# A change to a kernel

A Trainium2 kernel in raw Bass. Each change is traced through the code before it is run; then its result is given, and at the end why.

## The inputs

From the reference program:

~~~python
kernel_name = 'mk_prb_d1_jaxref_r8_756402'
_drawn_inputs = setup_inputs
def setup_inputs(seed: int=0):
    np.random.seed(seed)
    _w = jnp.asarray
    def _L0_attn_setup():
        import jax, jax.numpy as jnp
        import numpy as np
        HEADS = 16
        KV_HEADS = 8
        DIMS = 64
        IN_DIMS = 128
        B, S = (2, 256)
        def rope(x):
            seq_len, dim = (x.shape[-2], x.shape[-1])
            thetas = 1.0 / 1250 ** (jnp.arange(0, dim, 2) / dim)
            ang = jnp.arange(1, seq_len + 1)[:, None] * thetas[None, :]
            cos, sin = (jnp.cos(ang), jnp.sin(ang))
            xe, xo = (x[..., ::2], x[..., 1::2])
            real = xe * cos - xo * sin
            imag = xe * sin + xo * cos
            return jnp.stack([real, imag], axis=-1).reshape(x.shape)
        key = jax.random.key(seed)
        k1, k2, k3, k4, k5 = jax.random.split(key, 5)
        q = jax.random.normal(k1, (B, S, IN_DIMS), dtype=jnp.float32)
        sd = 1.0 / np.sqrt(IN_DIMS)
        Wq = jax.random.normal(k2, (IN_DIMS, HEADS * DIMS), dtype=jnp.float32) * sd
        Wk = jax.random.normal(k3, (IN_DIMS, KV_HEADS * DIMS), dtype=jnp.float32) * sd
        Wv = jax.random.normal(k4, (IN_DIMS, KV_HEADS * DIMS), dtype=jnp.float32) * sd
        Wo = jax.random.normal(k5, (HEADS * DIMS, IN_DIMS), dtype=jnp.float32) / np.sqrt(HEADS * DIMS)
        return {'q': q, 'Wq': Wq, 'Wk': Wk, 'Wv': Wv, 'Wo': Wo}
    _L0_attn_in = _L0_attn_setup()
    def _L0_ffn_setup():
        import jax, jax.numpy as jnp
        import numpy as np
        DIM = 128
        HIDDEN = 384
        SCALE = 1.0 / 127.0
        def _dequant(w_int, dtype):
            return w_int.astype(dtype) * jnp.asarray(SCALE, dtype)
        key = jax.random.key(seed)
        k_x, k_g, k_u, k_d = jax.random.split(key, 4)
        x = jax.random.normal(k_x, (4, 256, DIM), dtype=jnp.float32)
        w_gate = jax.random.randint(k_g, (HIDDEN, DIM), -127, 128, dtype=jnp.int32)
        w_up = jax.random.randint(k_u, (HIDDEN, DIM), -127, 128, dtype=jnp.int32)
        w_down = jax.random.randint(k_d, (DIM, HIDDEN), -127, 128, dtype=jnp.int32)
        return {'x': x, 'w_gate': w_gate, 'w_up': w_up, 'w_down': w_down}
    _L0_ffn_in = _L0_ffn_setup()
    _d = {'L0_attn_q': _L0_attn_in['q'], 'L0_attn_Wq': _L0_attn_in['Wq'], 'L0_attn_Wk': _L0_attn_in['Wk'], 'L0_attn_Wv': _L0_attn_in['Wv'], 'L0_attn_Wo': _L0_attn_in['Wo'], 'L0_ffn_w_gate': _L0_ffn_in['w_gate'], 'L0_ffn_w_up': _L0_ffn_in['w_up'], 'L0_ffn_w_down': _L0_ffn_in['w_down']}
    _x0 = _d['L0_attn_q']
    _d['L0_attn_q'] = jax.random.normal(jax.random.fold_in(jax.random.key(seed), 1), (4, 1024, 128), dtype=_x0.dtype)
    del _x0
    return _d
def setup_inputs(seed=0):
    import zlib
    import numpy as np
    out = dict(_drawn_inputs(seed))
    spreads = {}
    factors = {'L0_attn_Wq': 8.0, 'L0_attn_Wk': 8.0, 'L0_attn_Wv': 8.0, 'L0_attn_Wo': 8.0}
    for name, (base, spread) in spreads.items():
        noise = np.random.default_rng([zlib.crc32(name.encode()), seed]).standard_normal(out[name].shape)
        drawn = base * np.exp(spread * noise) if base else spread * noise
        out[name] = jnp.asarray(drawn.astype(out[name].dtype))
    for name, factor in factors.items():
        out[name] = (out[name] * factor).astype(out[name].dtype)
    return out
~~~

## The kernel

This version passes the check below. Parts that the changes do not touch are left out, as marked.

~~~python
import numpy as np
import concourse.bass as bass
from concourse import mybir
from contextlib import ExitStack
B, S, D = 4, 1024, 128
HEADS, DIMS = 16, 64
E = DIMS // 2
HG = 4
G = HEADS // HG
STEPS = B * G
UNITS = 2 * STEPS
HALF = S // 2
KT = S // 128
QT = HALF // 128
HID = 384
HT = HID // 128
NT = B * S // 128
SPLIT_K = 3 * E
SCORE_K = SPLIT_K + 2
RING = 4
EPS = 1e-5
TILES = HG * QT
PACKS = 2 * 13
UNITS_B = UNITS // B
CHUNKS = B * S // HALF
# ... lines 26 to 34 stand in the diff
    ["", "m pv", "", "m den_last m den_sum"],
    ["", "m pv", "", "m m"],
    ["", "m pv", "", "m transpose_den m"],
    ["", "m pv", "", "transpose_inv"],
    ["", "q0 pv", "", "q1 transpose_max"],
# ... lines 40 to 43 left out
EXP_OF = [n for h in range(HG) for n, heads in enumerate(EXPS) if h in heads]
# ... lines 45 to 47 left out
def build(nc, x, tables, w_qkv, wo_even, wo_odd, w_gu, w_down, ident_in, out):
# ... lines 49 to 51 left out
    NB = NW // 128
    xT_dram = nc.dram_tensor("xT_scratch", (128, 2, B * S), F32, kind="Internal").ap()
    w_dram = nc.dram_tensor("w_scratch", (128, G, 2, NW), F32, kind="Internal").ap()
    y_dram = nc.dram_tensor("y_scratch", (128, NT, D), F32, kind="Internal").ap()
    ctx = ExitStack()
    with ctx:
        def keep(name, shape, dt=F32, scope=ctx):
            return scope.enter_context(nc.sbuf_tensor(name, shape, dt))
        def sem(name):
            return ctx.enter_context(nc.semaphore(name))
        ident = keep("ident", [128, 128])
        ones = keep("ones", [128, E])
        w_stage = keep("w_stage", [128, 2, NB, 128], F32R)
        x_stage = keep("x_stage", [128, 2, S], F32R)
        table = keep("table", [128, 2, 4, HALF])
        rope = keep("rope", [128, 4, HALF])
        qk_stage = keep("qk_stage", [128, 4, 2, HALF], F32R)
        v_stage = keep("v_stage", [128, KT, 128])
        v_sb = [keep(f"v{n}", [128, KT, 128]) for n in range(2)]
        wo_sum = keep("wo_sum", [128, G, D])
        wo_stage = [keep(f"wo_stage{n}", [128, D]) for n in range(2)]
        row_max = keep("row_max", [128, TILES])
        max_hl = keep("max_hl", [128, 2, TILES])
        max_rows = keep("max_rows", [2 * TILES, 128])
        o_raw = keep("o_raw", [128, HALF])
        den = keep("den", [128, HALF])
        den_inv = keep("den_inv", [128, QT, HG])
        y_part = keep("y_part", [128, HALF])
        o_norm = keep("o_norm", [128, HALF])
        y_acc = keep("y_acc", [128, KT, D])
        wgu = keep("wgu", [128, 2, 2 * HT, 128], F32R)
        wdn = keep("wdn", [128, HT, D])
        qk_pack = [None, None]
        with ExitStack() as early:
            w_raw = keep("w_raw", [128, G, NB, 128], F32, early)
            wgu_int = keep("wgu_int", [128, 2 * HT, 128], I32, early)
            wdn_int = keep("wdn_int", [128, HT, D], I32, early)
        qk_pack[0] = keep("qk_pack0", [128, 2, 2, HG, HALF], F32R)
        with ExitStack() as early:
            w_split = keep("w_split", [128, G, 2, NB, 128], F32R, early)
            hidden = keep("hidden", [128, HT, HALF], F32, early)
            silu = keep("silu", [128, 2, HALF], F32, early)
            stats = keep("stats", [128, NT, 6], F32, early)
            mean_var = keep("mean_var", [128, NT, 2], F32, early)
            rstd = keep("rstd", [128, 4, NT], F32, early)
        qk_pack[1] = keep("qk_pack1", [128, 2, 2, HG, HALF], F32R)
        with ExitStack() as early:
            xT_hl = keep("xT_hl", [128, 2, B * S], F32R, early)
        prob = keep("prob", [128, RING, HG, HALF])
# ... lines 101 to 107 stand in the diff
        y_ffn = [o_raw, y_part, o_norm, den]
        bank_o = ctx.enter_context(nc.psum_tensor("bank_o", [128, 512], F32))
# ... lines 110 to 119 stand in the diff
        w_hi, w_lo, filled, gu_f, gu_hi, gu_lo, wo_done = (sem("w_hi"), sem("w_lo"), sem("filled"), sem("gu_f"),
                                                          sem("gu_hi"), sem("gu_lo"), sem("wo_done"))
        gate_ready, up_ready, silu_done, hid_done = sem("gate_ready"), sem("up_ready"), sem("silu_done"), sem("hid_done")
        down_ready, down_read, yf_done, rstd_done = sem("down_ready"), sem("down_read"), sem("yf_done"), sem("rstd_done")
        proj_ready, rope_read, rope_done, hi_done, lo_done, v_staged = (sem("proj_ready"), sem("rope_read"),
            sem("rope_done"), sem("hi_done"), sem("lo_done"), sem("v_staged"))
        max_ready, max_read, max_hi, max_lo, maxT_ready, maxT_read = (sem("max_ready"), sem("max_read"),
            sem("max_hi"), sem("max_lo"), sem("maxT_ready"), sem("maxT_read"))
        score_ready, prob_ready, pv_done, pair_done, sum_done, den_ready = (sem("score_ready"),
            sem("prob_ready"), sem("pv_done"), sem("pair_done"), sem("sum_done"), sem("den_ready"))
        o_read, den_read, denT_ready, inv_done, inv_spread, inv_ready = (sem("o_read"), sem("den_read"),
            sem("denT_ready"), sem("inv_done"), sem("inv_spread"), sem("inv_ready"))
        o_done, y_ready, y_read, y_added = sem("o_done"), sem("y_ready"), sem("y_read"), sem("y_added")
        block = ctx.enter_context(nc.Block())
        def at_least(eng, s, n):
            if isinstance(n, int) and n <= 0:
                return
            eng.wait_ge(s, n)
        def is_first(u):
            return isinstance(u, int) and u == 0
# ... lines 140 to 144 left out
        def is_second(u):
            return isinstance(u, int) and u <= 1
        def capped(n, most):
            return min(n, most) if isinstance(n, int) else n
        @block.sync
        def _(sp):
            sp.dma_start(x_all[:, 0:KT, :], x[0].rearrange("(n p) d -> p n d", p=128)).then_inc(x0_in, 16)
            sp.dma_start(ident[:], ident_in).then_inc(w_in, 16)
# ... lines 153 to 161 stand in the diff
                sp.dma_start(w_stage[:].bitcast(F32).rearrange("p a c m -> p a (c m)"),
                             w_dram[:, bass.ds(g, 1), :, :].rearrange("p g a n -> p (g a) n")).then_inc(wx_in, 16)
                sp.dma_start(x_stage[:].bitcast(F32), xT_dram[:, :, bass.ds(b * S, S)]).then_inc(wx_in, 16)
# ... lines 165 to 201 stand in the diff
                sp.dma_start(out[bass.ds(b, 1)].rearrange("b (n p) d -> p (b n) d", p=128), y_acc[:]).then_inc(out_done, 16)
            def step(s, b, g, last_pair):
                n = g % 2
                if not (last_pair and n == 1):
                    at_least(sp, pv_done, 16 * s)
                if not last_pair:
# ... lines 208 to 210 left out
                    load_wx(nxt % G, b + nxt // G)
                    load_tables(nxt % G)
                if not (last_pair and n == 1):
                    sp.wait_ge(lo_done, 4 * s + 6)
                    sp.wait_ge(v_staged, 2 * s + 3)
                    pack_half(1 - n, 0)
                sp.dma_start(wo_stage[n][:], wo_sum[:, g, :]).then_inc(wo_in, 16)
                if not (last_pair and n == 1):
                    sp.wait_ge(v_staged, 2 * s + 4)
                    sp.wait_ge(lo_done, 4 * s + 8)
                    pack_half(1 - n, 1)
                pack_max(2 * s + 1, n, 1)
                if g == 0 and not (isinstance(b, int) and b == 0):
# ... lines 224 to 226 left out
                    sp.dma_start(y_acc[:], y_dram[:, bass.ds(b * KT, KT), :]).then_inc(y_in, 16)
                if not (last_pair and n == 1):
                    pack_max(2 * s + 2, 1 - n, 0)
            def batch(b, last):
                for g in range(G):
                    step(4 * b + g, b, g, last and g >= G - 2)
            batch(0, False)
            with sp.Fori(1, B - 1) as b:
                batch(b, False)
            batch(B - 1, True)
            sp.wait_ge(y_added, UNITS)
            store_out(B - 1)
            sp.wait_ge(out_done, 16 * B)
        @block.tensor
        def _(pe):
            mm = nc.tensor.matmul
            def project(c, w, t, s, w_from=w_stage, x_from=x_stage):
                cols = slice(t * HALF, (t + 1) * HALF)
                if w_from is w_stage:
                    pe.wait_ge(wx_in, 32 * (s - 1))
                at_least(pe, rope_read, 4 * w + c - 3)
                for n, (a, r) in enumerate(((0, 0), (1, 0), (0, 1))):
                    last = mm(scores[:, c, :], w_from[:, a, c, :], x_from[:, r, cols], start=n == 0, stop=n == 2)
                last.then_inc(proj_ready, 1)
            def project_v(w, t, w_from=w_stage, x_from=x_stage):
                for j in range(QT):
                    at = t * HALF + j * 128
                    for n, (a, r) in enumerate(((0, 0), (1, 0), (0, 1))):
                        last = mm(bank_m[:, j * 128:(j + 1) * 128], x_from[:, r, at:at + 128], w_from[:, a, 4, :],
                                  start=n == 0, stop=n == 2)
                last.then_inc(proj_ready, 1)
            def max_tile(v, m, n, t, places=2):
                at_least(pe, max_read, TILES * v + m + 1 - places)
                h = m // QT
                for c in range(2):
                    last = mm(scores[:, 2 * (m % places) + c, :], qk_pack[n][0:SPLIT_K, 0, t, h, (m % QT) * 128:(m % QT + 1) * 128],
                              qk_pack[n][0:SPLIT_K, 1, c, h, :], start=True, stop=True)
                last.then_inc(max_ready, 1)
            def transpose_max(v):
                pe.wait_ge(max_lo, v + 1)
                if is_first(v):
                    pe.wait_ge(hid_done, FF)
                nc.tensor.transpose(bank_m[0:2 * TILES, 0:128], max_hl[:].rearrange("p a m -> p (a m)"), ident[:]).then_inc(maxT_ready, 1)
            def pv(u, kt, n):
                pe.wait_ge(prob_ready, NE * (KT * u + kt + 1))
                if kt == 0:
                    at_least(pe, o_read, u)
                for h in range(HG):
                    last = mm(bank_o[h * E:(h + 1) * E, :], v_sb[n][:, kt, h * E:(h + 1) * E], prob[:, kt % RING, h, :],
                              start=kt == 0, stop=kt == KT - 1)
                last.then_inc(pv_done, 1)
            def denominators(u, t, z):
                if z == 0:
                    at_least(pe, y_read, u)
                    pe.wait_ge(v_staged, capped(u + 5, UNITS))
                else:
                    pe.wait_ge(sum_done, 5 * u + 5)
                part = prob_sum[:, t] if z == 1 else prob[:, (KT - 1) % RING]
                for h in range(HG):
                    last = mm(bank_m[h * E:(h + 1) * E, :], ones[:], part[:, h, :], start=z == 0, stop=z == 1)
                if z == 1:
                    last.then_inc(den_ready, 1)
            def transpose_den(u):
                pe.wait_ge(den_read, u + 1)
                for j in range(QT):
                    last = nc.tensor.transpose(bank_m[:, j * 128:(j + 1) * 128], den[:, j * 128:(j + 1) * 128], ident[:])
                last.then_inc(denT_ready, 1)
            def transpose_inv(u):
                pe.wait_ge(inv_spread, u + 1)
                for j in range(QT):
                    last = nc.tensor.transpose(bank_m[:, j * 128:(j + 1) * 128], den[:, j * 128:(j + 1) * 128], ident[:])
                last.then_inc(inv_ready, 1)
            def project_out(u, n, s):
                pe.wait_ge(o_done, u + 1)
                pe.wait_ge(wo_in, 16 * (s + 1))
                pe.wait_ge(v_staged, capped(u + 6, UNITS))
                for j in range(QT):
                    last = mm(bank_m[:, j * D:(j + 1) * D], o_norm[:, j * 128:(j + 1) * 128], wo_stage[n][:], start=True, stop=True)
# ... lines 305 to 315 stand in the diff
                    project(c, w, w % 2, w // 2, w_split[:, w // 2], xT_hl)
            def project_v_early(w):
                at_least(pe, v_staged, w)
                project_v(w, w % 2, w_split[:, w // 2], xT_hl)
            pe.wait_ge(w_in, 32)
            for n in range(2):
                transpose_x(n)
            pe.wait_ge(xT_hi, 2)
# ... lines 324 to 331 stand in the diff
            gate_bank = [bank_o, bank_s[:, 0, :]]
            up_bank = [bank_m, bank_s[:, 1, :]]
            down_bank = scores[:, 3, :]
            def down(n):
                pe.wait_ge(hid_done, n + 1)
                if n % HT == 0:
                    at_least(pe, down_read, n // HT)
                for j in range(QT):
# ... lines 340 to 346 stand in the diff
                pe.wait_ge(xT_lo, n // HT + 1)
                for k, (dst, q) in enumerate(((gate_bank[n % 2], n % HT), (up_bank[n % 2], HT + n % HT))):
                    if k == 0:
                        at_least(pe, silu_done, n - 1)
                    else:
                        at_least(pe, hid_done, n - 1)
                        pe.wait_ge(v_staged, half + 1)
                    for z, (a, r) in enumerate(((0, 0), (1, 0), (0, 1))):
# ... lines 355 to 363 stand in the diff
                if n > 0:
# ... lines 365 to 383 stand in the diff
                u, s = 4 * i + 2 * j + t, 2 * i + j
                v, w = u + 1, u + 4
                v_n, v_t = (j, 1) if t == 0 else (1 - j, 0)
                do_max = not (last_pair and j == 1 and t == 1)
                tiles = iter(range(TILES))
                def between_scores(what):
                    if what == "m" and do_max:
                        m = next(tiles)
                        if m < 2:
                            pe.wait_ge(rope_read, capped(4 * u + 14 + 2 * m, 4 * UNITS))
# ... lines 394 to 404 left out
                    elif what == "transpose_max" and do_max:
                        at_least(pe, o_done, u)
                        transpose_max(v)
                    elif what in ("q0", "q1", "q2", "q3") and not last_pair:
                        if what == "q0":
                            pe.wait_ge(max_read, TILES * (v + 1))
                        project(int(what[1]), w, t, s + 2)
                    elif what == "v" and not last_pair:
                        pe.wait_ge(maxT_read, v + 1)
                        project_v(w, t)
                pe.wait_ge(max_packed, 16 * u + 16)
# ... lines 416 to 422 stand in the diff
                        mm(bank_s[:, h % 2, :],
                           qk_pack[j][0:SCORE_K, 1, kt // QT, h, (kt % QT) * 128:(kt % QT + 1) * 128],
                           qk_pack[j][0:SCORE_K, 0, t, h, :], start=True, stop=True).then_inc(score_ready, 1)
                        for what in PLAN[kt][h].split():
# ... lines 427 to 430 left out
                            elif not is_first(u):
                                pv(u - 1, KT - 1, j if t == 1 else 1 - j)
# ... lines 433 to 437 left out
            pv(UNITS - 1, KT - 1, 1)
            project_out(UNITS - 2, 1, STEPS - 1)
            denominators(UNITS - 1, 1, 0)
            denominators(UNITS - 1, 1, 1)
            transpose_den(UNITS - 1)
            transpose_inv(UNITS - 1)
            project_out(UNITS - 1, 1, STEPS - 1)
# ... lines 445 to 457 stand in the diff
                at_least(act, max_packed, 16 * v)
                nc.scalar.copy(max_rows[:], bank_m[0:2 * TILES, 0:128]).then_inc(maxT_read, 1)
            def root(k):
                act.wait_ge(var_done, k + 1)
                A(rstd[:, 1, GROUPS[k]], rstd[:, 0, GROUPS[k]], ACT.Sqrt).then_inc(sqrt_done, 1)
            def round_w(g):
                nc.scalar.copy(w_split[:, g, 0], w_raw[:, g]).then_inc(w_hi, 1)
            def round_x(n):
                act.wait_ge(xT_ready, n + 1)
                nc.scalar.copy(xT_hl[:, 0, n * 512:(n + 1) * 512], where[n][:, :]).then_inc(xT_hi, 1)
            root(0)
            act.wait_ge(w_in, 32)
            round_w(0)
            for n in range(2):
                round_x(n)
            act.wait_ge(gu_f, 1)
# ... lines 474 to 483 stand in the diff
                if c < 2:
                    act.wait_ge(gu_lo, 1)
                    to = y_acc[:, c * QT:(c + 1) * QT, :].rearrange("p n d -> p (n d)")
                else:
                    act.wait_ge(wo_done, 1)
# ... lines 489 to 491 left out
                nc.scalar.copy(to, scores[:, 3, :]).then_inc(down_read, 1)
            for n in range(FF):
                act.wait_ge(gate_ready, n + 1)
                at_least(act, hid_done, n - 1)
                A(silu[:, n % 2, :], gate_bank[n % 2][:, :], ACT.Silu).then_inc(silu_done, 1)
# ... lines 497 to 507 stand in the diff
            read_maxT(0)
            read_down(CHUNKS - 1)
            def read_o(u):
                act.wait_ge(pv_done, 8 * u + 8)
                at_least(act, o_done, u)
                nc.scalar.copy(o_raw[:], bank_o[:]).then_inc(o_read, 1)
            def read_den(u):
                act.wait_ge(den_ready, u + 1)
                at_least(act, inv_ready, u)
                nc.scalar.copy(den[:], bank_m[:]).then_inc(den_read, 1)
            def read_y(u):
                act.wait_ge(y_ready, u + 1)
                at_least(act, y_added, u)
                nc.scalar.copy(y_part[:], bank_m[:]).then_inc(y_read, 1)
            def slot(i, j, t, last_pair):
# ... lines 523 to 525 left out
                for kt in range(KT):
# ... lines 527 to 533 left out
                    for n, heads in enumerate(EXPS):
                        h = heads[0]
                        act.wait_ge(score_ready, 32 * u + 4 * kt + heads[-1] + 1)
                        A(prob[:, kt % RING, h:heads[-1] + 1, :], bank_s[:, h % 2:heads[-1] % 2 + 1, :], ACT.Exp).then_inc(prob_ready, 1)
                        for what in AFTER_EXP.get((kt, n), "").split():
                            if what == "o" and not first:
                                read_o(u - 1)
                            if what == "v" and not first and staged:
                                stage_v(u + 3, 1 - t, s + 1 + t)
                            if what == "q" and staged:
                                round_hi(0, u + 3, 1 - t, s + 1 + t)
                            if what == "k" and staged:
                                round_hi(1, u + 3, 1 - t, s + 1 + t)
                            if what == "y" and not is_second(u):
                                read_y(u - 2)
                            if what == "den" and not first:
                                read_den(u - 1)
                            if what == "max" and not (last_pair and j == 1 and t == 1):
                                read_maxT(u + 1)
            def body(i, last_pair):
# ... lines 554 to 559 stand in the diff
            read_den(UNITS - 1)
            read_y(UNITS - 1)
        @block.vector
        def _(dve):
            V = nc.vector
            def rotate(w, t, s, pair_of=None):
                at_least(dve, lo_done, 2 * w)
                dve.wait_ge(table_in, 16 * (s + 1))
                for c in range(4):
                    if pair_of is not None and c == PAIR_AFTER:
                        pair_sum(pair_of)
                    dve.wait_ge(proj_ready, 5 * w + c + 1)
                    V.tensor_tensor(rope[:, c, :], scores[:, c, :], table[:, t, c, :], ALU.mult).then_inc(rope_read, 1)
                for k in range(2):
                    dve.wait_ge(rope_read, 4 * w + 2 * k + 2)
                    V.tensor_tensor(rope[:, 2 * k, :], rope[:, 2 * k, :], rope[:, 2 * k + 1, :], ALU.add).then_inc(rope_done, 1)
            def reduce_tile(v, m, places=2):
                dve.wait_ge(max_ready, TILES * v + m + 1)
                at = 2 * (m % places)
                V.tensor_reduce(row_max[:, m:m + 1], scores[:, at:at + 2, :].rearrange("p c k -> p (c k)"),
                                axis=AX.X, op=ALU.max).then_inc(max_read, 1)
            def split_max(v):
                dve.wait_ge(max_read, TILES * v + TILES)
                at_least(dve, maxT_ready, v)
                V.tensor_copy(max_hl[:, 0, :].bitcast(F32R), row_max[:]).then_inc(max_hi, 1)
                dve.wait_ge(max_hi, v + 1)
                V.tensor_tensor(max_hl[:, 1, :], row_max[:], max_hl[:, 0, :], ALU.subtract).then_inc(max_lo, 1)
            V.memset(ones[:], 1.0).then_inc(filled, 1)
            def statistics(k):
                tiles = GROUPS[k]
                for n in range(tiles.start, tiles.stop):
                    V.bn_stats(stats[:, n, :], x_all[:, n, :]).then_inc(stats_done, 1)
                for n in range(tiles.start, tiles.stop):
                    dve.wait_ge(stats_done, n + 1)
                    V.bn_aggr(mean_var[:, n, :], stats[:, n, :]).then_inc(aggr_done, 1)
                dve.wait_ge(aggr_done, tiles.stop)
                V.tensor_scalar(rstd[:, 0, tiles], mean_var[:, tiles, 1], EPS, None, ALU.add).then_inc(var_done, 1)
                dve.wait_ge(sqrt_done, k + 1)
                V.reciprocal(rstd[:, 2, tiles], rstd[:, 1, tiles]).then_inc(newton, 1)
                dve.wait_ge(newton, 4 * k + 1)
                V.tensor_tensor(rstd[:, 3, tiles], rstd[:, 2, tiles], rstd[:, 2, tiles], ALU.mult).then_inc(newton, 1)
                dve.wait_ge(newton, 4 * k + 2)
                V.tensor_tensor(rstd[:, 1, tiles], rstd[:, 3, tiles], rstd[:, 0, tiles], ALU.mult).then_inc(newton, 1)
                dve.wait_ge(newton, 4 * k + 3)
# ... lines 604 to 615 stand in the diff
                V.tensor_tensor(w_split[:, g, 1], w_raw[:, g], w_split[:, g, 0].bitcast(F32), ALU.subtract).then_inc(w_lo, 1)
            def low_x(n):
                dve.wait_ge(xT_hi, n + 1)
                V.tensor_tensor(xT_hl[:, 1, n * 512:(n + 1) * 512], where[n][:, :],
                                xT_hl[:, 0, n * 512:(n + 1) * 512].bitcast(F32), ALU.subtract).then_inc(xT_lo, 1)
# ... lines 621 to 626 stand in the diff
            dve.wait_ge(ffn_in, 32)
            V.tensor_scalar(wgu_f, wgu_int[:], SCALE, None, ALU.mult).then_inc(gu_f, 1)
# ... lines 629 to 637 stand in the diff
                dve.wait_ge(silu_done, n + 1)
                dve.wait_ge(up_ready, n + 1)
                at_least(dve, down_ready, n + 1 - HT)
                V.tensor_tensor(hidden[:, n % HT, :], silu[:, n % 2, :], up_bank[n % 2][:, :], ALU.mult).then_inc(hid_done, 1)
                for _ in range(TILES_AT.get(n, 0)):
                    reduce_tile(0, tile, 1)
                    tile += 1
                if n in PROJECT_AT:
                    rotate(PROJECT_AT[n], PROJECT_AT[n] % 2, PROJECT_AT[n] // 2)
# ... lines 647 to 659 stand in the diff
                dve.wait_ge(pv_done, 8 * u + 5)
                V.tensor_tensor(prob[:, 4 % RING], prob[:, 4 % RING], prob[:, 5 % RING], ALU.add).then_inc(pair_done, 1)
            def invert(u):
                dve.wait_ge(denT_ready, u + 1)
                V.reciprocal(den_inv[:], bank_m[:].rearrange("p (j h e) -> p j h e", j=QT, h=HG)[:, :, :, 0]).then_inc(inv_done, 1)
                dve.wait_ge(inv_done, u + 1)
                V.tensor_copy(den[:].rearrange("p (j h e) -> p j h e", j=QT, h=HG),
                              den_inv[:].unsqueeze(3).to_broadcast([128, QT, HG, E])).then_inc(inv_spread, 1)
            def normalise(u):
                dve.wait_ge(inv_ready, u + 1)
                dve.wait_ge(o_read, u + 1)
                at_least(dve, y_ready, u)
                V.tensor_tensor(o_norm[:], o_raw[:], bank_m[:], ALU.mult).then_inc(o_done, 1)
            def slot(i, j, t, last_pair):
                u = 4 * i + 2 * j + t
                do_max = not (last_pair and j == 1 and t == 1)
                if do_max:
                    for m in range(TILES):
# ... lines 678 to 687 left out
                if not last_pair:
                    rotate(u + 4, t, 2 * i + j + 2, u)
# ... lines 690 to 696 left out
        @block.gpsimd
        def _(pool):
            TT = nc.gpsimd.tensor_tensor
            def split_lo(w, t):
# ... lines 701 to 708 stand in the diff
            pool.wait_ge(lo_done, 4)
            nc.gpsimd.memset(qk_pack[0][SPLIT_K:SCORE_K, 1].bitcast(F32), -1.0).then_inc(filled, 1)
            pool.wait_ge(filled, 2)
            def add_x(c):
                pool.wait_ge(down_read, c + 1)
                to = y_acc[:, c * QT:(c + 1) * QT, :].rearrange("p n d -> p (n d)") if c < 2 else y_ffn[c % 4][:]
                done = TT(to, to, x_all[:, c * QT:(c + 1) * QT, :].rearrange("p n d -> p (n d)"), ALU.add)
                if c < 2:
                    done.then_inc(y_in, 8)
                else:
                    done.then_inc(yf_done, 1)
            for c in range(CHUNKS):
                if c == 4:
                    split_lo(2, 0)
# ... lines 723 to 725 left out
            pool.wait_ge(down_ready, FF)
            pool.wait_ge(yf_done, CHUNKS - 2)
            nc.gpsimd.memset(qk_pack[1][SPLIT_K:SCORE_K, 1].bitcast(F32), -1.0).then_inc(filled, 1)
            pool.wait_ge(filled, 3)
            def add_probs(u, t):
                at_least(pool, den_ready, u - 1)
                pool.wait_ge(prob_ready, NE * (KT * u + 2))
                TT(prob_sum[:, t], prob[:, 0], prob[:, 1], ALU.add).then_inc(sum_done, 1)
                for n, kt in enumerate((2, 3, 4, 6)):
                    if kt == 4:
                        pool.wait_ge(pair_done, u + 1)
                    else:
                        pool.wait_ge(prob_ready, NE * (KT * u + kt + 1))
                    pool.wait_ge(sum_done, 5 * u + n + 1)
                    TT(prob_sum[:, t], prob_sum[:, t], prob[:, kt % RING], ALU.add).then_inc(sum_done, 1)
            def add_out(u, t, b):
                pool.wait_ge(y_read, u + 1)
                pool.wait_ge(y_in, 16 * b + 16)
                at_least(pool, y_added, u)
                y = y_acc[:, t * QT:(t + 1) * QT, :].rearrange("p n d -> p (n d)")
                TT(y, y_part[:], y, ALU.add).then_inc(y_added, 1)
            def slot(i, j, t, last_pair):
                u = 4 * i + 2 * j + t
                if not (last_pair and (j, t) != (0, 0)):
                    split_lo(u + 3, 1 - t)
# ... lines 751 to 758 left out
            add_out(UNITS - 2, 0, B - 1)
            add_out(UNITS - 1, 1, B - 1)
_INPUTS = ["x", "tables", "w_qkv", "wo_even", "wo_odd", "w_gu", "w_down", "ident_in"]
def _tables():
    f = np.float32
    def angles(dim):
        e = np.arange(0, dim, 2).astype(f) / f(dim)
        theta = f(1.0) / (np.float64(1250.0) ** e.astype(np.float64)).astype(f)
        a = (np.arange(1, S + 1).astype(f)[None, :] * theta[:, None]).astype(np.float64)
        return np.cos(a).astype(f), np.sin(a).astype(f)
    qc, qs = angles(HEADS * DIMS)
    kc, ks = angles(HEADS * E)
    p = _order().reshape(G, 128)
    half = f(0.5)
    sign = np.where(p % 2 == 0, f(-1), f(1))[:, :, None]
    t = np.stack([(qc + qs)[p] * half, (qc - qs)[p] * half, kc[p // 2], ks[p // 2] * sign], axis=2)
    t = t.reshape(G, 128, 4, 2, HALF).transpose(0, 1, 3, 2, 4)
    return np.ascontiguousarray(t.astype(f))
def _order():
    return (np.arange(HEADS)[:, None] * E + np.concatenate([np.arange(0, E, 2), np.arange(1, E, 2)])[None, :]).reshape(-1)
def kernel(**inputs):
# ... lines 780 to 784 left out
    swapped = p.reshape(HEADS, 2, E // 2)[:, ::-1].reshape(-1)
    cols = [wq[:, 2 * p], wq[:, 2 * p + 1], wk[:, p], wk[:, swapped], wv]
    w_qkv = np.stack([c.reshape(D, G, 128) for c in cols], axis=2).transpose(1, 0, 2, 3).reshape(G, D, 5 * 128)
    pairs = wo.reshape(G, 128, 2, D)
    gu = np.concatenate([np.asarray(inputs["L0_ffn_w_gate"]), np.asarray(inputs["L0_ffn_w_up"])], axis=0)
    arrays = {
        "x": x,
        "tables": _tables(),
# ... lines 793 to 795 left out
        "w_gu": np.ascontiguousarray(gu.T.reshape(D, 2 * HT, 128)),
        "w_down": np.ascontiguousarray(np.asarray(inputs["L0_ffn_w_down"]).T.reshape(HT, 128, D).transpose(1, 0, 2)),
# ... lines 798 to 801 left out
    out = nc.dram_tensor("out", (B, S, D), mybir.dt.float32, kind="ExternalOutput").ap()
# ... lines 803 to 805 left out
~~~

## The check

Each version is built for the chip and then run in the instruction-level simulator with its race detector on. The run must end, and the outputs must be finite and agree with the reference within bounds. A version can fail by a data race, a semaphore race, a deadlock, NaN or inf, wrong values, a read of memory that it has not written, or a refusal by the build. The simulator fills memory that was never written with NaN and refuses most reads of bytes that still belong to an earlier tile.

## Change 1, to the kernel above

~~~diff
--- before.py
+++ after.py
@@ -26,9 +26,9 @@
 FF = CHUNKS * HT
 SCALE = float(np.float32(1.0 / 127.0))
 GROUPS = [slice(0, KT), slice(KT, NT)]
-TILES_AT = {n: 2 if n in (19, 21) else 1 for n in range(10, FF)}
-PROJECT_AT = {3: 1, 12: 2, 18: 3}
-TRANSPOSE_AT = {2: 1, 6: 2, 9: 3}
+TILES_AT = {n: 1 for n in range(6, 6 + TILES)}
+PROJECT_AT = {12: 2, 18: 3}
+TRANSPOSE_AT = {HT * c - 2: c for c in range(2, CHUNKS)}
 PLAN = [
     ["", "m pv", "", "m m"],
     ["", "m pv", "", "m project_out m"],
@@ -101,7 +101,7 @@
         with ExitStack() as early:
             x_all = keep("x_all", [128, NT, D], F32, early)
         prob_sum = keep("prob_sum", [128, 2, HG, HALF])
-        xn = [v_sb[b % 2] for b in range(B)]
+        xn = [v_sb[min(c // 2, 1)][:, c % 2 * QT:(c % 2 + 1) * QT, :] for c in range(CHUNKS)]
         wgu_f = y_acc[:, 0:2 * HT, :]
         wo_e = o_norm[:].rearrange("p (g d) -> p g d", g=G)
         wo_o = den[:].rearrange("p (g d) -> p g d", g=G)
@@ -110,10 +110,12 @@
         bank_m = ctx.enter_context(nc.psum_tensor("bank_m", [128, 512], F32))
         bank_s = ctx.enter_context(nc.psum_tensor("bank_s", [128, 2, 512], F32))
         scores = ctx.enter_context(nc.psum_tensor("scores", [128, 4, 512], F32))
-        where = [bank_o, bank_s[:, 0, :]] + 3 * [scores[:, 1, :], scores[:, 2, :]]
+        where = [bank_o, bank_s[:, 0, :]] + (CHUNKS - 2) * [scores[:, 2, :]]
         x0_in, x_in, w_in, ffn_in, wo_loaded = sem("x0_in"), sem("x_in"), sem("w_in"), sem("ffn_in"), sem("wo_loaded")
+        x0_saved = sem("x0_saved")
         w_saved, xT_saved, wx_in, table_in = sem("w_saved"), sem("xT_saved"), sem("wx_in"), sem("table_in")
         y_saved, y_in = [sem(f"y_saved{n}") for n in range(4)], sem("y_in")
+        head_packed, v_packed = [sem(f"head_packed{h}") for h in range(HG)], sem("v_packed")
         packed, max_packed, wo_in, out_done = sem("packed"), sem("max_packed"), sem("wo_in"), sem("out_done")
         stats_done, aggr_done, var_done, sqrt_done = sem("stats_done"), sem("aggr_done"), sem("var_done"), sem("sqrt_done")
         newton, xn_done, xT_ready, xT_hi, xT_lo = sem("newton"), sem("xn_done"), sem("xT_ready"), sem("xT_hi"), sem("xT_lo")
@@ -153,9 +155,9 @@
             sp.dma_start(w_raw[:].rearrange("p g c m -> p g (c m)"), w_qkv.rearrange("g p n -> p g n")).then_inc(w_in, 16)
             sp.dma_start(wgu_int[:], w_gu).then_inc(ffn_in, 16)
             sp.dma_start(wdn_int[:], w_down).then_inc(ffn_in, 16)
+            sp.dma_start(table[:], tables[0]).then_inc(table_in, 16)
             for b in range(1, B):
                 sp.dma_start(x_all[:, b * KT:(b + 1) * KT, :], x[b].rearrange("(n p) d -> p n d", p=128)).then_inc(x_in, 16)
-            sp.dma_start(table[:], tables[0]).then_inc(table_in, 16)
             sp.dma_start(wo_e, wo_even).then_inc(wo_loaded, 16)
             sp.dma_start(wo_o, wo_odd).then_inc(wo_loaded, 16)
             def load_wx(g, b):
@@ -165,37 +167,48 @@
             def load_tables(g):
                 sp.dma_start(table[:].rearrange("p t c q -> p (t c q)"),
                              tables[bass.ds(g, 1)].rearrange("g p t c q -> p (g t c q)")).then_inc(table_in, 16)
+            def pack_head(n, t, h, done):
+                for r, parts in enumerate((slice(0, 3, 2), slice(0, 4, 3), slice(1, 3))):
+                    sp.dma_start(qk_pack[n][r * E:(r + 1) * E, :, t, h, :].bitcast(F32),
+                                 qk_stage[h * E:(h + 1) * E, parts, t, :].bitcast(F32)).then_inc(done, 16)
             def pack_half(n, t):
                 for h in range(HG):
-                    for r, parts in enumerate((slice(0, 3, 2), slice(0, 4, 3), slice(1, 3))):
-                        sp.dma_start(qk_pack[n][r * E:(r + 1) * E, :, t, h, :].bitcast(F32),
-                                     qk_stage[h * E:(h + 1) * E, parts, t, :].bitcast(F32)).then_inc(packed, 16)
+                    pack_head(n, t, h, packed)
                 sp.dma_start(v_sb[n][:, t * QT:(t + 1) * QT, :], v_stage[:, t * QT:(t + 1) * QT, :]).then_inc(packed, 16)
             def pack_max(v, n, t):
                 sp.wait_ge(maxT_read, v + 1)
                 sp.dma_start(qk_pack[n][SPLIT_K:SCORE_K, 0, t].bitcast(F32).rearrange("r h q -> r (h q)"),
                              max_rows[:]).then_inc(max_packed, 16)
-            sp.wait_ge(rope_read, 8)
-            load_tables(1)
             sp.wait_ge(lo_done, 4)
-            sp.wait_ge(v_staged, 2)
-            sp.wait_ge(xT_ready, 6)
             sp.wait_ge(w_hi, G)
             sp.wait_ge(w_lo, G)
             sp.wait_ge(gu_f, 2)
-            pack_half(0, 0)
-            pack_half(0, 1)
+            for h in range(HG):
+                for t in range(2):
+                    pack_head(0, t, h, head_packed[h])
+            sp.wait_ge(rope_read, 8)
+            load_tables(1)
+            sp.wait_ge(v_staged, 2)
+            sp.wait_ge(xT_ready, 2)
+            for t in range(2):
+                sp.dma_start(v_sb[0][:, t * QT:(t + 1) * QT, :], v_stage[:, t * QT:(t + 1) * QT, :]).then_inc(v_packed, 16)
             sp.dma_start(w_dram, w_split[:].rearrange("p g a c m -> p g a (c m)").bitcast(F32)).then_inc(w_saved, 16)
-            sp.wait_ge(xT_hi, NT // 4)
-            sp.wait_ge(xT_lo, NT // 4)
-            sp.dma_start(xT_dram, xT_hl[:].bitcast(F32)).then_inc(xT_saved, 16)
+            sp.wait_ge(xT_hi, 2)
+            sp.wait_ge(xT_lo, 2)
+            sp.dma_start(xT_dram[:, :, 0:S], xT_hl[:, :, 0:S].bitcast(F32)).then_inc(x0_saved, 16)
             for c in range(2, CHUNKS):
+                if c % 2 == 1:
+                    batch_of = slice(c // 2 * S, (c // 2 + 1) * S)
+                    sp.wait_ge(xT_hi, c + 1)
+                    sp.wait_ge(xT_lo, c + 1)
+                    sp.dma_start(xT_dram[:, :, batch_of], xT_hl[:, :, batch_of].bitcast(F32)).then_inc(xT_saved, 16)
                 if c == CHUNKS - 1:
                     pack_max(0, 0, 0)
                 sp.wait_ge(yf_done, c - 1)
                 sp.dma_start(y_dram[:, c * QT:(c + 1) * QT, :].rearrange("p n d -> p (n d)"), y_ffn[c % 4][:]).then_inc(y_saved[c % 4], 16)
             sp.wait_ge(w_saved, 16)
-            sp.wait_ge(xT_saved, 16)
+            sp.wait_ge(x0_saved, 16)
+            sp.wait_ge(xT_saved, 16 * (B - 1))
             for n in range(4):
                 sp.wait_ge(y_saved[n], 16 * len(range(n, CHUNKS, 4)) - (16 if n < 2 else 0))
             def store_out(b):
@@ -305,11 +318,11 @@
                 last.then_inc(y_ready, 1)
             def transpose_x(n):
                 pe.wait_ge(xn_done, 4 * n + 4)
-                if n > 3:
-                    pe.wait_ge(xT_hi, n - 1)
-                    pe.wait_ge(xT_lo, n - 1)
+                if n > 2:
+                    pe.wait_ge(xT_hi, n)
+                    pe.wait_ge(xT_lo, n)
                 for k in range(4):
-                    last = nc.tensor.transpose(where[n][:, k * 128:(k + 1) * 128], xn[n // 2][:, n % 2 * 4 + k, :], ident[:])
+                    last = nc.tensor.transpose(where[n][:, k * 128:(k + 1) * 128], xn[n][:, k, :], ident[:])
                 last.then_inc(xT_ready, 1)
             def project_early(w):
                 for c in range(4):
@@ -324,8 +337,9 @@
             pe.wait_ge(xT_lo, 2)
             pe.wait_ge(w_hi, 1)
             pe.wait_ge(w_lo, 1)
-            project_early(0)
-            project_v_early(0)
+            for w in range(2):
+                project_early(w)
+                project_v_early(w)
             pe.wait_ge(gu_lo, 1)
             pe.wait_ge(gu_hi, 1)
             pe.wait_ge(gu_f, 2)
@@ -340,7 +354,7 @@
                     last = mm(down_bank[:, j * D:(j + 1) * D], hidden[:, n % HT, j * 128:(j + 1) * 128], wdn[:, n % HT, :],
                               start=n % HT == 0 and j == 0, stop=n % HT == HT - 1 and j == QT - 1)
                 last.then_inc(down_ready, 1)
-            tile, half = 0, 0
+            tile, half = 0, 1
             for n in range(FF):
                 cols = slice(n // HT * HALF, (n // HT + 1) * HALF)
                 pe.wait_ge(xT_hi, n // HT + 1)
@@ -355,9 +369,7 @@
                         last = mm(dst[:, :], wgu[:, a, q, :], xT_hl[:, r, cols], start=z == 0, stop=z == 2)
                     last.then_inc(gate_ready if k == 0 else up_ready, 1)
                 for _ in range(TILES_AT.get(n, 0)):
-                    if tile == 0:
-                        pe.wait_ge(packed, 16 * PACKS)
-                        pe.wait_ge(xT_lo, NT // 4)
+                    pe.wait_ge(head_packed[tile // QT], 96)
                     pe.wait_ge(rope_read, 4 * half + 2)
                     max_tile(0, tile, 0, 0, 1)
                     tile += 1
@@ -365,19 +377,21 @@
                     pe.wait_ge(rope_read, 4 * half + 4)
                     down(n - 1)
                 if n in TRANSPOSE_AT:
-                    for k in range(2):
-                        transpose_x(2 * TRANSPOSE_AT[n] + k)
+                    pe.wait_ge(rope_read, 4 * half + 3)
+                    transpose_x(TRANSPOSE_AT[n])
                 if n in PROJECT_AT:
                     half = PROJECT_AT[n]
                     at_least(pe, max_read, tile)
                     pe.wait_ge(down_read, n // HT)
-                    pe.wait_ge(xT_lo, 4 if half == 1 else NT // 4)
-                    pe.wait_ge(w_lo, half // 2 + 1)
+                    pe.wait_ge(xT_hi, sum(at <= n for at in TRANSPOSE_AT) + 2)
+                    pe.wait_ge(xT_lo, sum(at <= n for at in TRANSPOSE_AT) + 2)
+                    pe.wait_ge(w_lo, 2)
                     project_early(half)
                     pe.wait_ge(hid_done, n + 1)
                     project_v_early(half)
             transpose_max(0)
             down(FF - 1)
+            pe.wait_ge(v_packed, 32)
             pe.wait_ge(down_read, CHUNKS)
             pe.wait_ge(filled, 2)
             def slot(i, j, t, last_pair):
@@ -416,7 +430,7 @@
                 if isinstance(u, int) and u == 2:
                     pe.wait_ge(filled, 3)
                 if do_max and t == 1:
-                    pe.wait_ge(packed, 16 * PACKS * (s + 2))
+                    pe.wait_ge(packed, 16 * PACKS * (s + 1))
                 for kt in range(KT):
                     for h in range(HG):
                         at_least(pe, prob_ready, NE * (KT * u + kt) + (EXP_OF[h - 2] + 1 if h > 1 else EXP_OF[h + 2] + 1 - NE))
@@ -445,13 +459,20 @@
         @block.scalar
         def _(act):
             A = nc.scalar.activation
+            def stage_free(s):
+                if isinstance(s, int) and s == 1:
+                    for h in range(HG):
+                        act.wait_ge(head_packed[h], 96)
+                    act.wait_ge(v_packed, 32)
+                else:
+                    at_least(act, packed, 16 * PACKS * (s - 1))
             def round_hi(c, w, t, s):
                 act.wait_ge(rope_done, 2 * w + c + 1)
-                at_least(act, packed, 16 * PACKS * s)
+                stage_free(s)
                 nc.scalar.copy(qk_stage[:, 2 * c, t, :], rope[:, 2 * c, :]).then_inc(hi_done, 1)
             def stage_v(w, t, s):
                 act.wait_ge(proj_ready, 5 * w + 5)
-                at_least(act, packed, 16 * PACKS * s)
+                stage_free(s)
                 nc.scalar.copy(v_stage[:, t * QT:(t + 1) * QT, :].rearrange("p n d -> p (n d)"), bank_m[:]).then_inc(v_staged, 1)
             def read_maxT(v):
                 act.wait_ge(maxT_ready, v + 1)
@@ -474,10 +495,12 @@
             nc.scalar.copy(wgu[:, 0], wgu_f).then_inc(gu_hi, 1)
             for g in range(1, G):
                 round_w(g)
-            root(1)
-            stage_v(0, 0, 0)
-            for c in range(2):
-                round_hi(c, 0, 0, 0)
+            for w in range(2):
+                stage_v(w, w, 0)
+                for c in range(2):
+                    round_hi(c, w, w, 0)
+                if w == 0:
+                    root(1)
             gate_bank = [bank_o, bank_s[:, 0, :]]
             def read_down(c):
                 act.wait_ge(down_ready, HT * (c + 1))
@@ -497,11 +520,10 @@
                 if n > 0 and n % HT == 0:
                     read_down(n // HT - 1)
                 if n in TRANSPOSE_AT:
-                    for k in range(2):
-                        round_x(2 * TRANSPOSE_AT[n] + k)
+                    round_x(TRANSPOSE_AT[n])
                 if n in PROJECT_AT:
                     stage_v(PROJECT_AT[n], PROJECT_AT[n] % 2, PROJECT_AT[n] // 2)
-                if 0 < PROJECT_AT.get(n - 2, 0) < 3:
+                if PROJECT_AT.get(n - 2) == 2:
                     w = PROJECT_AT[n - 2]
                     for c in range(2):
                         round_hi(c, w, w % 2, w // 2)
@@ -554,6 +576,8 @@
                 for j in range(2):
                     for t in range(2):
                         slot(i, j, t, last_pair)
+            act.wait_ge(x0_saved, 16)
+            act.wait_ge(xT_saved, 16 * (B - 1))
             pairs_of_steps(act, body)
             read_o(UNITS - 1)
             read_y(UNITS - 2)
@@ -604,12 +628,13 @@
                 V.tensor_scalar(rstd[:, 3, tiles], rstd[:, 1, tiles], -0.5, 1.5, ALU.mult, ALU.add).then_inc(newton, 1)
                 dve.wait_ge(newton, 4 * k + 4)
                 V.tensor_tensor(rstd[:, 1, tiles], rstd[:, 2, tiles], rstd[:, 3, tiles], ALU.mult).then_inc(rstd_done, 1)
-            def normalise_x(b):
-                dve.wait_ge(rstd_done, min(b, 1) + 1)
-                at_least(dve, xT_ready, 2 * b - 2)
-                for n in range(KT):
-                    at = b * KT + n
-                    V.tensor_scalar(xn[b][:, n, :], x_all[:, at, :], mean_var[:, at, 0:1], rstd[:, 1, at:at + 1],
+            def normalise_x(c):
+                dve.wait_ge(rstd_done, min(c // 2, 1) + 1)
+                if c >= 4:
+                    dve.wait_ge(xT_ready, c - 1)
+                for k in range(QT):
+                    at = c * QT + k
+                    V.tensor_scalar(xn[c][:, k, :], x_all[:, at, :], mean_var[:, at, 0:1], rstd[:, 1, at:at + 1],
                                     ALU.subtract, ALU.mult).then_inc(xn_done, 1)
             def low_w(g):
                 dve.wait_ge(w_hi, g + 1)
@@ -621,6 +646,7 @@
             dve.wait_ge(x0_in, 16)
             statistics(0)
             normalise_x(0)
+            normalise_x(1)
             low_w(0)
             for n in range(2):
                 low_x(n)
@@ -629,9 +655,10 @@
             V.tensor_scalar(wdn[:], wdn_int[:], SCALE, None, ALU.mult).then_inc(gu_f, 1)
             dve.wait_ge(gu_hi, 1)
             V.tensor_tensor(wgu[:, 1], wgu_f, wgu[:, 0].bitcast(F32), ALU.subtract).then_inc(gu_lo, 1)
+            rotate(0, 0, 0)
             dve.wait_ge(x_in, 16 * (B - 1))
             statistics(1)
-            rotate(0, 0, 0)
+            rotate(1, 1, 0)
             up_bank = [bank_m, bank_s[:, 1, :]]
             tile = 0
             for n in range(FF):
@@ -647,13 +674,7 @@
                 if n + 1 in TRANSPOSE_AT:
                     normalise_x(TRANSPOSE_AT[n + 1])
                 if n in TRANSPOSE_AT:
-                    for k in range(2):
-                        low_x(2 * TRANSPOSE_AT[n] + k)
-                if n < G - 1:
-                    low_w(n + 1)
-                if n == 5:
-                    dve.wait_ge(wo_loaded, 32)
-                    V.tensor_tensor(wo_sum[:], wo_e, wo_o, ALU.add).then_inc(wo_done, 1)
+                    low_x(TRANSPOSE_AT[n])
             split_max(0)
             def pair_sum(u):
                 dve.wait_ge(prob_ready, NE * (KT * u + 6))
@@ -701,8 +722,14 @@
                 for k in range(2):
                     pool.wait_ge(hi_done, 2 * w + k + 1)
                     TT(qk_stage[:, 2 * k + 1, t, :], rope[:, 2 * k, :], qk_stage[:, 2 * k, t, :].bitcast(F32), ALU.subtract).then_inc(lo_done, 1)
-            for w in range(2):
-                split_lo(w, w % 2)
+            for g in range(1, G):
+                pool.wait_ge(w_hi, g + 1)
+                pool.wait_ge(w_lo, g)
+                TT(w_split[:, g, 1], w_raw[:, g], w_split[:, g, 0].bitcast(F32), ALU.subtract).then_inc(w_lo, 1)
+            split_lo(0, 0)
+            pool.wait_ge(wo_loaded, 32)
+            TT(wo_sum[:], wo_e, wo_o, ALU.add).then_inc(wo_done, 1)
+            split_lo(1, 1)
             pool.wait_ge(w_hi, G)
             pool.wait_ge(w_lo, G)
             pool.wait_ge(gu_f, 2)
~~~

### Trace

1. Hunks in order.
 - Constants: tiles move to n=6..21, `PROJECT_AT={12:2,18:3}`, `TRANSPOSE_AT={4:2,7:3,10:4,13:5,16:6,19:7}`.
 - `xn`: per-chunk views of `v_sb[0]` (c=0,1) and `v_sb[1]` halves (c≥2). `where`: chunks 2..7 all in `scores[:,2,:]`.
 - New semaphores: `x0_saved`, `head_packed[4]`, `v_packed`.
 - sync: table load earlier; step 0 packed head by head; `xT_dram` saved per batch.
 - tensor: `transpose_x` waits, two early projections, `half=1`, new tile, transpose and project waits, `packed` threshold s+1.
 - scalar: `stage_free`, both early halves staged, one `round_x` per point, waits on the saves before the slots.
 - vector: `normalise_x` per chunk, `rotate(0)` and `rotate(1)` early, low weights and `wo_sum` removed.
 - gpsimd: low weights for g=1..3 and `wo_sum` added.

2. Start-up, question: do the engines block each other? PE runs `project_early(0)`, then `project_early(1)` with `rope_read` ≥ 4+c-3 = 1..4. Vector gives these in `rotate(0,0,0)`, now ahead of `statistics(1)`. Scalar runs `stage_v(0)` (`proj_ready` 5), `round_hi` on w=0 (`rope_done` 1,2), then `root(1)` (`var_done` 2). Vector reaches that `var_done` after `rotate(0)`, and gets `sqrt_done` 2 back. Pool runs `split_lo(0,0)` on `hi_done` 1,2, giving `lo_done` 2, which `rotate(1,1,0)` needs. PE's `project_v_early(1)` waits `v_staged` 1. Scalar's `stage_v(1)` waits `proj_ready` 10. Every wait has an earlier supplier; no cycle.

3. Low weights on Pool. `pool.wait_ge(w_hi, g + 1)` and `pool.wait_ge(w_lo, g)`: vector's `low_w(0)` makes `w_lo` 1, and Pool makes 2, 3, 4 strictly in turn, so PE's `w_lo` 1 and 2 each have one meaning. PE reads `w_split[:,1]` at n=12 after `w_lo` 2. Operands are all SBUF; Pool touches no PSUM, which the Trainium skill's PSUM page forbids. The form (F32R out, bitcast F32 in) matches `split_lo`. `wo_sum` waits `wo_loaded` 32, both loads complete. `read_down` for c≥2 waits `wo_done` 1 before `o_norm` and `den` are overwritten. The sync queue reads `wo_sum` only after `yf_done`, which follows those copies; ordered.

4. Overlays. `qk_pack0` lies over `w_raw`, `wgu_int`, `wdn_int`. Head packing follows `lo_done` 4, `w_hi` G, `w_lo` G, `gu_f` 2: all their readers finished, the moved Pool reads included. `v_sb[0]` is overwritten by the V copy after `xT_ready` 2, and only chunks 0 and 1 live there now. The old wait on 6 therefore has no remaining purpose. `v_sb[1]` is packed first in `step(0)`, after the chunk loop has waited `xT_hi` 8.

5. `head_packed[h]`: 2 halves × 3 DMAs × 16 = 96, and only a wait for the full 96 exists. A partial sum cannot satisfy it, which the Trainium skill's DMA page requires. `max_tile(0,tile,0,0,1)` at tile 0 reads head 0, half 0 of q and both halves c of k; head 0's 96 covers both. Tile 15 at n=21 reads head 3; covered.

6. `stage_free`: s=0 gives a negative count, no wait. s=1 waits four times 96 plus `v_packed` 32. s=2 waits `packed` 416, namely the 26 DMAs of step 1. `packed` no longer counts step 0, so each threshold falls by one step. PE's `packed` at s=0,t=1 is 416, matching the `qk_pack[1]` that max tiles of u=2 need. At s=14 it is 416·15, and steps 1..15 are packed: exact. Pack for step 2 cannot start before staging that itself waited 416, so increments do not mix. The test `isinstance(s, int) and s == 1` needs the first pair unrolled; `pairs_of_steps` is left out, yet `is_first` and the `u == 2` test need the same.

7. `scores[:,2]` timing, question: can a transpose land on a projection not yet read, or the reverse?
 - n=4: PE waits `rope_read` 4·1+3 = 7, so `rotate(1)` has read column 2. Then `transpose_x(2)` on `xn_done` 12, from vector's n=3.
 - n=7: `xT_hi` 3 and `xT_lo` 3 show chunk 2 read by both engines.
 - n=12: `sum(at <= n)` = 3, so `xT_hi`, `xT_lo` ≥ 5; chunk 4 read before `project_early(2)`.
 - n=13: `rope_read` 11, column 2 of w=2 read.
 - n=18: 5+2 = 7, chunk 6 read.
 - n=19: `rope_read` 15, then chunk 7. PE's n=21 waits `xT_hi` 8 and `xT_lo` 8, long before slot 0's m=1 tile uses columns 2 and 3.
 Scalar and vector never read the bank together, since `low_x` waits `xT_hi`. No collision.

8. Other columns. Tiles use 0 and 1 after `rope_read` 4·half+2; projections wait `max_read` = tile, which is 7 at n=12, met by vector's reduce at n=12 before `rotate(2)`. Column 3: `down(n-1)` waits `rope_read` 4·half+4, and projections wait `down_read` 4 and 6. Scalar's `read_down(3)` at n=12 precedes its `stage_v(2)`. `bank_m`: n=0 up waits `v_staged` 2; n=12 V waits `hid_done` 13; later up waits `v_staged` 3. Closed.

9. `normalise_x`: c=2,3 write fresh halves of `v_sb[1]`; c=4 at vector n=9 waits `xT_ready` 3, which means chunk 2's transpose finished; c=7 waits 6, chunk 5's. `xn_done` 4n+4 follows chunk order: 4, 8, 12, up to 32. PE's gate matmuls need `xT_lo` 3 at n=6 (made at n=4), 4 at n=9 (n=7), 8 at n=21 (n=19). All are supplied earlier.

10. Middle chain: `rotate(3)` at n=18 waits `lo_done` 6. Pool's `split_lo(2,0)` before `add_x(4)` needs `hi_done` 5,6, given by scalar at n=14 after `stage_free(1)`. The sync queue has already issued those packs, since nothing before them waits on n≥0 work. `table_in` 32 needs `load_tables(1)`, issued once `rope_read` is 8; `rotate(2)` supplies nothing to it. No cycle.

11. Saves and `prob`. `prob` (4·4·512·4 = 32768 bytes) lies over `xT_hl` (2·4096·4 = 32768). Could the first exponent overwrite a save in flight? Scalar now waits `x0_saved` 16 and `xT_saved` 48 before the slots. The three batch saves share a semaphore, but only the full 48 is awaited. Their issue points need `xT_hi` 4, 6, 8 (n=7, 13, 19), and they come before `pack_max(0,0,0)`, so scalar's wait is fed. PE's xT reads end before `transpose_max(0)`, which waits `hid_done` 24. Sync waits both semaphores before `load_wx` reads `xT_dram`.

12. y saves: c=3, 5, 7 now wait for xT first. `read_down(6)` at n=21 reuses buffer 2; c=2 was sent after `yf_done` 1. Its guard is in lines left out and is not changed. Chunk 7's buffer was sent at c=3, whose xT wait is met at n=7. No new blocking.

13. PE before slot 0 waits `v_packed` 32, so `pv` reads a complete `v_sb[0]`; heads were all awaited at tiles 0..15. The riskiest new access is the transpose into the shared `scores[:,2,:]`, closed by `pe.wait_ge(rope_read, 4 * half + 3)` and the `xT_lo` waits before each projection. Arithmetic is unchanged. No fault stands; the forecast is a pass, with residual doubt from left-out lines.

Verdict before the run: it passes the check (chance of passing: 85 in 100).

### Result

The version passed the check.

## Why change 1 passed

A near version failed with a data race:

~~~text
RaceCondition: Single-core race (core 0)
WRITE(prob) without proper synchronization with prior op READ(xT_hl) that updates xT_saved to 16, but this WRITE only waited on xT_saved >= 0. The prior op is SDMA packets on HWDGE queue of SP (qSPDynamicHW) engines 0,1,2,3,4,5,6,7,8,9,10,11,12,13,14,15 (#45 on engine 0).
Prior Instruction I-113 :  SP DMACopy wait:S[xT_lo]>=8 out=[dt.float32@xT_scratch_set+1024:[[4096, 256], [1, 1], [1, 3072]]] in=[dt.float32@xT_hl_set+1024:[[8192, 128], [4096, 2], [1, 3072]]] queue=qSPDynamicHW mode=Copy oob_is_err=True cce_op=AluOpType.bypass single_packet=False ant_dge_precooked=False  update:S[xT_saved]+=16
[cut]
~~~

From that version to this one:

~~~diff
--- before.py
+++ after.py
@@ -198,8 +198,10 @@
             sp.dma_start(xT_dram[:, :, 0:S], xT_hl[:, :, 0:S].bitcast(F32)).then_inc(x0_saved, 16)
             for c in range(2, CHUNKS):
+                if c % 2 == 1:
+                    batch_of = slice(c // 2 * S, (c // 2 + 1) * S)
+                    sp.wait_ge(xT_hi, c + 1)
+                    sp.wait_ge(xT_lo, c + 1)
+                    sp.dma_start(xT_dram[:, :, batch_of], xT_hl[:, :, batch_of].bitcast(F32)).then_inc(xT_saved, 16)
                 if c == CHUNKS - 1:
-                    sp.wait_ge(xT_hi, NT // 4)
-                    sp.wait_ge(xT_lo, NT // 4)
-                    sp.dma_start(xT_dram[:, :, S:], xT_hl[:, :, S:].bitcast(F32)).then_inc(xT_saved, 16)
                     pack_max(0, 0, 0)
                 sp.wait_ge(yf_done, c - 1)
@@ -207,5 +209,5 @@
             sp.wait_ge(w_saved, 16)
             sp.wait_ge(x0_saved, 16)
-            sp.wait_ge(xT_saved, 16)
+            sp.wait_ge(xT_saved, 16 * (B - 1))
             for n in range(4):
                 sp.wait_ge(y_saved[n], 16 * len(range(n, CHUNKS, 4)) - (16 if n < 2 else 0))
@@ -575,4 +577,6 @@
                     for t in range(2):
                         slot(i, j, t, last_pair)
+            act.wait_ge(x0_saved, 16)
+            act.wait_ge(xT_saved, 16 * (B - 1))
             pairs_of_steps(act, body)
             read_o(UNITS - 1)
~~~

`prob` occupies the bytes of `xT_hl`, so the first exponents can overwrite a source that the sync queue is still saving to `xT_dram`. What keeps this right is scalar's `act.wait_ge(x0_saved, 16)` and `act.wait_ge(xT_saved, 16 * (B - 1))` directly before `pairs_of_steps(act, body)`. At 48, all three batch saves have finished reading; scalar writes `prob` only afterwards.

The near version lacked both scalar waits. Its single save of `xT_dram[:, :, S:]` was issued at `c == CHUNKS - 1` after `xT_lo` 8. The message names that DMA as I-113: wait `S[xT_lo]>=8`, offset 1024, 3072 columns, update `xT_saved`. It reports a `WRITE(prob)` that "only waited on xT_saved >= 0". The writing instruction is not named; it is likely one of slot 0's first `ACT.Exp` activations.

Splitting the save per batch does not order the last piece, which is still issued in the last chunk's trip; the scalar waits do that. That PE's own matmul reads of `xT_hl` have finished shows nothing by itself about the save's reads. The deciding rule comes from the message: the `WRITE(prob)` must be ordered after the completion of the save that updates `xT_saved`; the Trainium skill's DMA page adds that a count below a DMA's full 16 does not show completion.

Before the change, the save was issued ahead of every y store. No printed scalar wait names it, so its protection likely lies in left-out lines.

The trace in hindsight. The forecast was right. Step 11 decided it: it found the overlay of `prob` on `xT_hl`, recounted here as 32768 bytes each, and the scalar waits for 16 and 48. Step 13 ranked the transpose into `scores[:,2,:]` as the riskiest access; the near run instead shows the overlay of step 11 failing. Step 6 rests on the left-out `pairs_of_steps`, and step 12 on a left-out guard for the reused y buffer. The pass settles both doubts for the simulator; nothing here was run on a chip.

To carry over. When DMA saves out of a buffer are moved later or split, check that the engine which first writes the overlaid buffer is ordered after the completion of every save, the last one included, for example by waiting for its full count.
